# A change to a kernel

A Trainium2 kernel in raw Bass. Each change is traced through the code before it is run; then its result is given, and at the end why.

## The inputs

From the reference program:

~~~python
kernel_name = 'mk_gnn_resnorm_d1_gnn_r64_60270e'
_drawn_inputs = setup_inputs
def setup_inputs(seed: int=0):
    np.random.seed(seed)
    _w = jnp.asarray
    def _rec_inputs():
        import jax
        import jax.numpy as jnp
        _gk = jax.random.key(seed)
        x = -0.000202 + 1 * jax.random.normal(jax.random.fold_in(_gk, 1), (50000, 128), jnp.float32)
        src = jax.random.randint(jax.random.fold_in(_gk, 2), (12500,), 0, 50000, jnp.int32)
        dst = jnp.minimum((50000 * jax.random.uniform(jax.random.fold_in(_gk, 3), (12500,)) ** 2.0).astype(jnp.int32), 49999)
        _o = jnp.argsort(dst, stable=True)
        src = src[_o]
        dst = dst[_o]
        edge_attr_128 = -5.16925e-05 + 1.00005 * jax.random.normal(jax.random.fold_in(_gk, 11), (12500, 128), jnp.float32)
        return (x, src, dst, edge_attr_128)
    x, src, dst, edge_attr_128 = _rec_inputs()
    def _L0_gnn_setup():
        import jax, jax.numpy as jnp
        import numpy as np
        N_NODES = 50000
        N_EDGES = 12500
        X_DIM = 128
        HID = 128
        IN_CH = X_DIM + HID
        OUT_CH = 128
        key = jax.random.key(seed)
        ks = jax.random.split(key, 10)
        x = jax.random.normal(ks[0], (N_NODES, X_DIM), dtype=jnp.float32)
        edge_index = jax.random.randint(ks[1], (2, N_EDGES), 0, N_NODES, dtype=jnp.int64)
        edge_attr = jax.random.normal(ks[2], (N_EDGES, HID), dtype=jnp.float32)
        def lin(k, fan_in, fan_out):
            k1, k2 = jax.random.split(k)
            bound = 1.0 / np.sqrt(fan_in)
            W = jax.random.uniform(k1, (fan_in, fan_out), minval=-bound, maxval=bound, dtype=jnp.float32)
            b = jax.random.uniform(k2, (fan_out,), minval=-bound, maxval=bound, dtype=jnp.float32)
            return (W, b)
        W0, b0 = lin(ks[3], IN_CH, HID)
        W2, b2 = lin(ks[4], HID, HID)
        W3, b3 = lin(ks[5], HID, OUT_CH)
        return {'x': x, 'edge_index': edge_index, 'edge_attr': edge_attr, 'W0': W0, 'b0': b0, 'W2': W2, 'b2': b2, 'W3': W3, 'b3': b3}
    _L0_gnn_all = _L0_gnn_setup()
    _L0_gnn_in = {k: v for k, v in _L0_gnn_all.items() if k in ('W0', 'b0', 'W2', 'b2', 'W3', 'b3')}
    del _L0_gnn_all
    return {'x': x, 'src': src, 'dst': dst, 'edge_attr_128': edge_attr_128, 'L0_gnn_W0': _L0_gnn_in['W0'], 'L0_gnn_b0': _L0_gnn_in['b0'], 'L0_gnn_W2': _L0_gnn_in['W2'], 'L0_gnn_b2': _L0_gnn_in['b2'], 'L0_gnn_W3': _L0_gnn_in['W3'], 'L0_gnn_b3': _L0_gnn_in['b3']}
def setup_inputs(seed=0):
    import zlib
    import numpy as np
    out = dict(_drawn_inputs(seed))
    spreads = {}
    factors = {'L0_gnn_b0': 5.114}
    for name, (base, spread) in spreads.items():
        noise = np.random.default_rng([zlib.crc32(name.encode()), seed]).standard_normal(out[name].shape)
        drawn = base * np.exp(spread * noise) if base else spread * noise
        out[name] = jnp.asarray(drawn.astype(out[name].dtype))
    for name, factor in factors.items():
        out[name] = (out[name] * factor).astype(out[name].dtype)
    return out
~~~

## The kernel

This version passes the check below. Parts that the changes do not touch are left out, as marked.

~~~python
from contextlib import ExitStack
import concourse.bass as bass
from concourse import mybir
ALU = mybir.AluOpType
ACT = mybir.ActivationFunctionType
AX_X = mybir.AxisListType.X
F32 = mybir.dt.float32
BF16 = mybir.dt.bfloat16
I32 = mybir.dt.int32
P = 128
J = 4
EP = 125
DIG = 256
UNIT = 5
NPAY = 4
EPS = 1e-5
ROUND = 12582912.0
SKIP = 65536.0
def gnn_resnorm(nc, x, src, attr, W0, b0, W2, b2, W3, b3, key_rows, x_rows, out):
    N, F = x.shape
    E = src.shape[0]
    assert F == P and E % (EP * J) == 0 and N < DIG * DIG and N < SKIP
    EC = E // EP
    ROWS = J * P
    COLS = J * EP
    ND = -(-N // ROWS)
    NE = EC // J
    NI = ND + NE
    SLOTS = 4
    PASS = EC // UNIT
    LAG = 4
    STEPS = PASS + LAG
    HEAD = 4
    AT_PASS = (HEAD, HEAD + STEPS)
    AT_KEYS = HEAD + 2 * STEPS
    AT_SUMS = AT_KEYS + 4
    AT_GATHER = AT_SUMS + NE - 1
    KEY_PARTS = 5
    AHEAD = 2
    LOOP_GATHER = (ND - 1 - AHEAD - AT_GATHER) // 4
    MID = AT_GATHER + 4 * LOOP_GATHER
    GATHER_END = AT_GATHER + NE - 1
    AT_EDGES = -(-(ND + 5) // 4) * 4
    LOOP_EDGES = (NI - AHEAD - AT_EDGES) // 4
    STEPS_END = NI + 5
    HALF = 16
    BLOCK = P // HALF
    BLOCKS = -(-EC // BLOCK)
    assert PASS % 4 == 0 and LAG == 4 and (NE - 1) % 4 == 0 and EC % UNIT == 0 and HALF * HALF == DIG
    assert MID <= GATHER_END <= AT_EDGES and GATHER_END - NE + 1 + AHEAD < ND
    with ExitStack() as ctx:
        def sb(name, shape, dt=F32):
            return ctx.enter_context(nc.sbuf_tensor(name, shape, dt))
        def psum(name):
            return ctx.enter_context(nc.psum_tensor(name, [P, J * P], F32))
        def sem(name):
            return ctx.enter_context(nc.semaphore(name))
# ... lines 58 to 91 left out
        before = sb("before", [P, P], BF16)
# ... lines 93 to 98 left out
        with ExitStack() as sorting:
            def sb_sort(name, shape, dt=F32):
                return sorting.enter_context(nc.sbuf_tensor(name, shape, dt))
# ... lines 102 to 121 left out
        half_sum = sb("half_sum", [P, HALF])
        digit_sum = sb("digit_sum", [P, DIG])
        totals = sb("totals", [P, DIG])
        start = sb("start", [P, DIG])
        start_i = sb("start_i", [P, 3, DIG], I32)
        start_b = sb("start_b", [P, 2, 2, DIG], BF16)
        picked = sb("picked", [P, 2, DIG])
        pos = sb("pos", [P, EC])
        quot = sb("quot", [P, EC])
        pos_col = sb("pos_col", [P, EC])
        pos_row = sb("pos_row", [P, EC])
        key = sb("key", [P, EC + 1])
        key_i = sb("key_i", [P, EC], I32)
        edge_f = sb("edge_f", [P, EC])
        edge_i = sb("edge_i", [P, EC], I32)
        dup = sb("dup", [P, EC])
        target = sb("target", [P, EC])
        target_i = sb("target_i", [P, EC], I32)
        keyT = sb("keyT", [P, EP])
        keyB = sb("keyB", [P, E])
        attr_sb = sb("attr_sb", [P, SLOTS, J, P])
        same = sb("same", [P, 2 * J, EP])
        lastT = sb("lastT", [P, EC])
        last_w = sb("last_w", [P, P])
        carry = sb("carry", [P, 2, COLS])
        attr_idx = sb("attr_idx", [P, SLOTS, J], I32)
        x_idx = sb("x_idx", [P, SLOTS, J], I32)
        out_idx = sb("out_idx", [P, SLOTS, J], I32)
        xg_sb = sb("xg_sb", [P, 2, J * P])
        x_sb = sb("x_sb", [P, SLOTS, J * P])
        xT = sb("xT", [P, SLOTS, J * P])
        e1 = sb("e1", [P, 2, J * P])
        e2 = sb("e2", [P, 2, J * P])
        m1 = sb("m1", [P, 2, J * P])
        m2 = sb("m2", [P, 2, J * P])
        h1 = sb("h1", [P, 2, J * P])
        h2 = sb("h2", [P, 2, J * P])
        sq = sb("sq", [P, J, P])
        ssq = sb("ssq", [P, 2, J])
        var_eps = sb("var_eps", [P, 2, J])
        rstd = sb("rstd", [P, 2, J])
        o_sb = sb("o_sb", [P, SLOTS, J * P])
        weights_loaded = sem("weights_loaded")
        src_loaded = sem("src_loaded")
        consts_made = sem("consts_made")
        dve_chain = sem("dve_chain")
        pool_waits = sem("pool_waits")
        sp_waits = sem("sp_waits")
        setup_mm = sem("setup_mm")
        b3_ready = sem("b3_ready")
        biases_ready = sem("biases_ready")
        onehot_ready = sem("onehot_ready")
        tables_cleared = sem("tables_cleared")
        nibbles_ready = sem("nibbles_ready")
        blocks_counted = sem("blocks_counted")
        digits_folded = sem("digits_folded")
        hist_done = sem("hist_done")
        start_ready = sem("start_ready")
        rank_ready = sem("rank_ready")
        rank_free = sem("rank_free")
        place_known = sem("place_known")
        col_ready = sem("col_ready")
        pay_act = sem("pay_act")
        pay_pool = sem("pay_pool")
        pay_last_ready = sem("pay_last_ready")
        place_free = sem("place_free")
        permuted = sem("permuted")
        pay_ready = sem("pay_ready")
        key_ready = sem("key_ready")
        key_mm = sem("key_mm")
        keyT_ready = sem("keyT_ready")
        keys_stored = sem("keys_stored")
        keyB_loaded = sem("keyB_loaded")
        index_ready = sem("index_ready")
        attr_idx_ready = sem("attr_idx_ready")
        attr_loaded = [sem(f"attr_loaded{k}") for k in range(SLOTS)]
        same_ready = sem("same_ready")
        same_free = sem("same_free")
        sum_ready = sem("sum_ready")
        last_ready = sem("last_ready")
        last_mm = sem("last_mm")
        last_w_ready = sem("last_w_ready")
        carry_ready = sem("carry_ready")
        x_loaded = [sem(f"x_loaded{k}") for k in range(SLOTS)]
        x_gathered = [sem(f"x_gathered{k}") for k in range(2)]
        x_stashed = [sem(f"x_stashed{k}") for k in range(2)]
        x_idx_ready = sem("x_idx_ready")
        xT_ps_ready = sem("xT_ps_ready")
        xT_ready = sem("xT_ready")
        l1_ready = sem("l1_ready")
        exp1_ready = sem("exp1_ready")
        min1_ready = sem("min1_ready")
        h1_ready = sem("h1_ready")
        l2_ready = sem("l2_ready")
        exp2_ready = sem("exp2_ready")
        min2_ready = sem("min2_ready")
        h2_ready = sem("h2_ready")
        z_ready = sem("z_ready")
        ssq_ready = sem("ssq_ready")
        var_ready = sem("var_ready")
        var_by_pool = sem("var_by_pool")
        rstd_ready = sem("rstd_ready")
        o_ready = sem("o_ready")
        stored = [sem(f"stored{k}") for k in range(SLOTS)]
        scattered = [sem(f"scattered{k}") for k in range(SLOTS)]
        DENSE_ON = [len(range(k, ND, SLOTS)) for k in range(SLOTS)]
        def at_least(eng, semaphore, const, reg=0):
            if isinstance(reg, int):
                if const + reg > 0:
                    eng.wait_ge(semaphore, const + reg)
            else:
                assert const >= 0, const
                eng.wait_ge(semaphore, reg + const)
        def carried_at_least(eng, carrier, semaphore, const, reg=0):
            at_least(eng, semaphore, const, reg)
            if not isinstance(reg, int):
                eng.sem_inc(carrier, 1)
        def cut(ap, const, reg, size):
            if isinstance(reg, int):
                return ap[:, const + reg:const + reg + size]
            return ap[:, bass.ds(reg + const, size)]
        def times(reg, k):
            return reg * k
        def in_pass(batch):
            return 0 <= batch < PASS
        def in_sort(s):
            return AT_PASS[0] <= s < AT_KEYS
        def is_edge(c):
            return c >= ND
        def item_in(c):
            return 0 <= c < NI
        def cols(c):
            return COLS if is_edge(c) else ROWS
        def rows(c):
            return slice(0, EP if is_edge(c) else P)
        def none(*_):
            return []
        def walk(eng, step, hist=none, sort_batch=none, finish=none, first=none, keys=none, before_sums=none, sums=none, middle=none,
                 gather=none, after_gather=none, last=none):
            for c in range(HEAD):
                step(c, 0, 0, hist(c))
            for n in range(2):
                finish(n)
                for t in range(LAG):
                    step(AT_PASS[n] + t, 0, 0, sort_batch(n, t, 0))
                with eng.Fori(0, (PASS - LAG) // 4) as m:
                    for u in range(4):
                        t = LAG + u
                        step(AT_PASS[n] + t, m * 4, m, sort_batch(n, t, m * 4))
                for t in range(PASS, STEPS):
                    step(AT_PASS[n] + t, 0, 0, sort_batch(n, t, 0))
            finish(2)
            first()
            for c in range(AT_KEYS, AT_SUMS):
                step(c, 0, 0, keys(c - AT_KEYS))
            before_sums()
            with eng.Fori(0, (NE - 1) // 4 - 1) as m:
                for u in range(4):
                    step(AT_SUMS + u, m * 4, m, sums(u, m * 4))
            for g in range(NE - 5, NE - 1):
                step(AT_SUMS + g, 0, 0, sums(g, 0))
            middle()
            with eng.Fori(0, LOOP_GATHER) as m:
                for u in range(4):
                    step(AT_GATHER + u, m * 4, m, gather(u, m * 4))
            for c in range(MID, AT_EDGES):
                if c == GATHER_END:
                    after_gather()
                if c == ND + 5:
                    last()
                step(c, 0, 0, gather(c - AT_GATHER, 0) if c < GATHER_END else [])
            if GATHER_END == AT_EDGES:
                after_gather()
            if AT_EDGES == ND + 5:
                last()
            with eng.Fori(0, LOOP_EDGES) as m:
                for u in range(4):
                    step(AT_EDGES + u, m * 4, m, [])
            for c in range(AT_EDGES + 4 * LOOP_EDGES, STEPS_END):
                step(c, 0, 0, [])
        def run(parts, beside):
            beside = list(beside)
            for part in parts:
                part()
                if beside:
                    beside.pop(0)()
            for part in beside:
                part()
        block = ctx.enter_context(nc.Block())
        @block.sync
        def _(sp):
            sp.dma_start(src_i[0:EP, :], src.rearrange("(p c) -> p c", p=EP)).then_inc(src_loaded, 16)
            sp.dma_start(w0x[:], W0[0:P, :]).then_inc(weights_loaded, 16)
            sp.dma_start(w0e[:], W0[P:2 * P, :]).then_inc(weights_loaded, 16)
            sp.dma_start(w2[:], W2[:, :]).then_inc(weights_loaded, 16)
            sp.dma_start(w3[:], W3[:, :]).then_inc(weights_loaded, 16)
            for k, b in enumerate((b0, b2, b3)):
                sp.dma_start(b_in[:, k:k + 1], b.rearrange("(p a) -> p a", a=1)).then_inc(weights_loaded, 16)
            def rows_of(ap, c, m):
                if c == ND - 1:
                    part = ap[N - ROWS:N, :]
                elif isinstance(m, int):
                    part = ap[c * ROWS:(c + 1) * ROWS, :]
                else:
                    part = ap[bass.ds(m * (4 * ROWS) + c * ROWS, ROWS), :]
                return part.rearrange("(p j) f -> p (j f)", p=P)
            def x_rows_of(e, r):
                part = x_rows[bass.ds(r * EP + e * EP, EP), :] if not isinstance(r, int) else x_rows[e * EP:(e + 1) * EP, :]
                return part
            def stash(e, r):
                carried_at_least(sp, sp_waits, x_gathered[e % 2], 64 * (e // 2 + 1), times(r, 32))
                sp.dma_start(x_rows_of(e, r), xg_sb[0:EP, e % 2, :]).then_inc(x_stashed[e % 2], 16)
            def load(c, m4, m):
                k = c % SLOTS
                if not item_in(c):
                    return
                carried_at_least(sp, sp_waits, xT_ps_ready, c - SLOTS + 1, m4)
                if not is_edge(c):
                    sp.dma_start(x_sb[:, k, :], rows_of(x, c, m)).then_inc(x_loaded[k], 16)
                else:
                    e = c - ND
                    carried_at_least(sp, sp_waits, x_stashed[e % 2], 16 * (e // 2 + 1), times(m, 32))
                    sp.dma_start(x_sb[0:EP, k, :], x_rows_of(e, m4)).then_inc(x_loaded[k], 16)
            def step(c, m4, m, beside):
                load(c + AHEAD, m4, m)
                i = c - 4
                if 0 <= i < ND:
                    carried_at_least(sp, sp_waits, o_ready, i + 1, m4)
                    if i == ND - 1:
                        sp.wait_ge(stored[(i - 1) % SLOTS], 16 * DENSE_ON[(i - 1) % SLOTS])
                    sp.dma_start(rows_of(out, i, m), o_sb[:, i % SLOTS, :]).then_inc(stored[i % SLOTS], 16)
                for part in beside:
                    part()
            for c in range(AHEAD):
                load(c, 0, 0)
            def first():
                sp.wait_ge(keyT_ready, 1)
                sp.dma_start(key_rows.rearrange("(c e) -> c e", e=EP), keyT[0:EC, :]).then_inc(keys_stored, 16)
                sp.wait_ge(keys_stored, 16)
                load_keys(0)
            def load_keys(part):
                size = E // KEY_PARTS
                sp.dma_start(keyB[:, part * size:(part + 1) * size],
                             key_rows[part * size:(part + 1) * size].rearrange("(a e) -> a e", a=1).to_broadcast([P, size]))\
                    .then_inc(keyB_loaded, 16)
            def keys(c):
                return [lambda part=part: load_keys(part) for part in (2 * c + 1, 2 * c + 2) if part < KEY_PARTS]
            walk(sp, step, first=first, keys=keys, gather=lambda e, r: [lambda: stash(e, r)], after_gather=lambda: stash(NE - 1, 0))
            for k in range(SLOTS):
                sp.wait_ge(stored[k], 16 * DENSE_ON[k])
        @block.gpsimd
        def _(pool):
# ... lines 374 to 376 left out
            nc.gpsimd.memset(nibble_hot[:], 0.0).then_inc(tables_cleared, 1)
            pool.wait_ge(biases_ready, 1)
            def sort_batch(n, t, r):
                b = t - 3
                if not in_pass(b):
                    return []
                def one(u):
                    def do():
                        c = UNIT * b + u
                        done = n * EC + c
                        if u == 0:
                            carried_at_least(pool, pool_waits, pay_pool, done, times(r, UNIT))
                            nc.gpsimd.tensor_copy(pay_last[0:EP, :], cut(pay[0:EP, NPAY - 1, :], c, times(r, UNIT), UNIT))\
                                .then_inc(pay_last_ready, 1)
                            carried_at_least(pool, pool_waits, pay_last_ready, n * PASS + b + 1, r)
                        carried_at_least(pool, pool_waits, col_ready, done + 1, times(r, UNIT))
                        carried_at_least(pool, pool_waits, place_free, done + 1, times(r, UNIT))
                        nc.gpsimd.tensor_scalar(col_pay[0:EP, UNIT * (b % 2) + u, NPAY - 1, :],
                                                col_hot[0:EP, UNIT * (b % 4) + u, :],
                                                pay_last[0:EP, u:u + 1], None, ALU.mult).then_inc(pay_pool, 1)
                    return do
                return [one(u) for u in range(UNIT)]
            def gather_attr(g, r):
                gp = g % SLOTS
                carried_at_least(pool, pool_waits, same_free, 2 * J + J * (g - SLOTS + 1), times(r, J))
                carried_at_least(pool, pool_waits, attr_idx_ready, g + 1, r)
                for j in range(J):
                    nc.gpsimd.indirect_dma_start(
                        out=attr_sb[0:EP, gp, j, :], out_offset=None, in_=attr[:, :],
                        in_offset=bass.IndirectOffsetOnAxis(ap=attr_idx[0:EP, gp, j:j + 1], axis=0),
                    ).then_inc(attr_loaded[gp], 16)
            def gather_x(e, r):
                gp = e % 2
                carried_at_least(pool, pool_waits, x_stashed[gp], 16 * (e // 2), times(r, 8))
                carried_at_least(pool, pool_waits, x_idx_ready, e + 1, r)
                for j in range(J):
                    nc.gpsimd.indirect_dma_start(
                        out=xg_sb[0:EP, gp, j * P:(j + 1) * P], out_offset=None, in_=x[:, :],
                        in_offset=bass.IndirectOffsetOnAxis(ap=x_idx[0:EP, e % SLOTS, j:j + 1], axis=0),
                    ).then_inc(x_gathered[gp], 16)
            def scatter_out(c, m4, m):
                k = c % SLOTS
                e = c - ND
                carried_at_least(pool, pool_waits, o_ready, c + 1, m4)
                for j in range(J):
                    nc.gpsimd.indirect_dma_start(
                        out=out[:, :], out_offset=bass.IndirectOffsetOnAxis(ap=out_idx[0:EP, k, j:j + 1], axis=0),
                        in_=o_sb[0:EP, k, j * P:(j + 1) * P], in_offset=None,
                        bounds_check=N - 1, oob_is_err=False,
                    ).then_inc(scattered[k], 16)
            def step(c, m4, m, beside):
                for part in beside:
                    part()
                if item_in(c - 5) and is_edge(c - 5):
                    scatter_out(c - 5, m4, m)
                if item_in(c - 3):
                    i = c - 3
                    q = rows(i)
                    if in_sort(c):
                        carried_at_least(pool, pool_waits, ssq_ready, i + 1, m4)
                        nc.gpsimd.tensor_scalar(var_eps[q, i % 2, :], ssq[q, i % 2, :], EPS, None, ALU.add).then_inc(var_by_pool, 1)
                        at_least(pool, var_by_pool, i + 1 - (HEAD - 3), m4)
                    else:
                        at_least(pool, var_ready, i + 1 - (2 * STEPS if c >= AT_KEYS else 0), m4)
                    carried_at_least(pool, pool_waits, o_ready, i - 1, m4)
                    nc.gpsimd.tensor_tensor(rstd[q, i % 2, :], var_eps[q, i % 2, :], neg_half[q, :], ALU.pow)\
                        .then_inc(rstd_ready, 1)
            def finish(n):
                if n < 2:
                    pool.wait_ge(pay_ready, n + 1)
            def first():
                gather_attr(0, 0)
                gather_attr(1, 0)
            def last():
                for k in range(SLOTS):
                    pool.wait_ge(stored[k], 16 * DENSE_ON[k])
            walk(pool, step, finish=finish, first=first, last=last,
                 sort_batch=sort_batch,
                 sums=lambda g, r: [lambda: gather_attr(g + 2, r)] if g + 2 < NE else [],
                 middle=lambda: gather_x(0, 0),
                 gather=lambda e, r: [lambda: gather_x(e + 1, r)])
            for k in range(SLOTS):
                pool.wait_ge(scattered[k], 64 * len([i for i in range(ND, NI) if i % SLOTS == k]))
        @block.tensor
        def _(pe):
            T = nc.tensor
            def small_products():
                pe.sem_inc(place_free, 2 * UNIT)
                pe.sem_inc(same_free, 2 * J)
                pe.sem_inc(sum_ready, 2)
                pe.wait_ge(weights_loaded, 16 * 7)
                pe.wait_ge(b3_ready, 1)
                T.matmul(l1_ps[:, 0:1], w2[:], minus_one[:], start=True, stop=True)
                T.matmul(l2_ps[:, 0:1], center[:], b_in[:, 2:3], start=True, stop=False)
                T.matmul(l2_ps[:, 0:1], w3c[:], minus_one[:], start=False, stop=True).then_inc(setup_mm, 1)
                pe.wait_ge(b3_ready, 2)
                T.matmul(z_ps[0][:, 0:1], w0x[:], bias_x[:], start=True, stop=True).then_inc(setup_mm, 1)
                pe.wait_ge(biases_ready, 1)
                for k in range(2):
                    mm = T.transpose(z_ps[k][0:3, 0:P], bias_parts[:, k, :], ident[:])
                mm.then_inc(setup_mm, 1)
                pe.wait_ge(biases_ready, 2)
            def clear(bank, first):
                return T.matmul(bank[0:EP, :], ones[0:EP, 0:EP], zeros_b[0:EP, :], start=first, stop=not first,
                                skip_group_check=True)
            def hist(c):
                n = c // 2
                bank = rank_ps[n]
                def count_blocks():
                    pe.wait_ge(nibbles_ready, n + 1)
                    for g in range(BLOCKS):
                        mm = T.matmul(bank[:, 0:P], nibble_hot[0:EP, 0, g * P:(g + 1) * P], nibble_hot[0:EP, 1, g * P:(g + 1) * P],
                                      start=(g == 0), stop=(g == BLOCKS - 1))
                    mm.then_inc(blocks_counted, 1)
                def total():
                    pe.wait_ge(digits_folded, n + 1)
                    T.matmul(bank[0:EP, 0:DIG], ones_f[:, 0:EP], digit_sum[:], start=True, stop=True).then_inc(hist_done, 1)
                return [count_blocks if c % 2 == 0 else total]
            def sort_batch(n, t, r):
                reg = times(r, UNIT)
# ... lines 497 to 506 left out
                def place(u):
                    b = t - 4
                    done = n * EC + UNIT * b + u
                    at_least(pe, pay_act, done + 1, reg)
                    at_least(pe, pay_pool, done + 1, reg)
                    T.matmul(perm_ps[0:EP, 0:NPAY * EC], row_hot[0:EP, UNIT * (b % 4) + u, :],
                             col_pay[0:EP, UNIT * (b % 2) + u, :, :].rearrange("p k c -> p (k c)"),
                             start=False, stop=False, skip_group_check=True).then_inc(place_free, 1)
                def piece(u):
                    if in_pass(t - 1):
                        rank(u)
                    if in_pass(t - 4):
                        place(u)
                return [lambda u=u: piece(u) for u in range(UNIT)]
            def finish(n):
                if n > 0:
# ... lines 523 to 533 left out
            def first():
                pe.wait_ge(key_ready, 1)
                T.matmul(rank_ps[0][0:EP, 0:EC], next_row[0:EP, 0:EP], key[0:EP, 0:EC], start=True, stop=False)
                T.matmul(rank_ps[0][0:EP, 0:EC], next_col[0:EP, 0:EP], key[0:EP, 1:EC + 1],
                         start=False, stop=True).then_inc(key_mm, 1)
                T.transpose(perm_ps[0:EC, 0:EP], key[0:EP, 0:EC], ident[0:EP, 0:EP]).then_inc(key_mm, 1)
                pe.wait_ge(index_ready, 1)
            def sums(g, r):
                def one(j):
                    def do():
                        if j == 0:
                            at_least(pe, attr_loaded[g % SLOTS], 64 * (g // SLOTS + 1), times(r, 64 // SLOTS))
                            at_least(pe, sum_ready, g + 1, r)
                        at_least(pe, same_ready, J * g + j + 1, times(r, J))
                        T.matmul(rank_ps[g % 2][:, j * EP:(j + 1) * EP], attr_sb[0:EP, g % SLOTS, j, :],
                                 same[0:EP, J * (g % 2) + j, :],
                                 start=(j == 0), stop=(j == J - 1), skip_group_check=True).then_inc(same_free, 1)
                    return do
                return [one(j) for j in range(J)]
            def middle():
                for part in sums(NE - 1, 0):
                    part()
                pe.wait_ge(last_ready, 1)
                T.matmul(perm_ps[0:EC, 0:P], lastT[:], w0e[:], start=True, stop=True).then_inc(last_mm, 1)
            def add_bias(ps, k, n, done):
                T.matmul(ps, bias_rows[0:3, k, :], ones_row[0:3, 0:n], start=False, stop=True).then_inc(done, 1)
# ... lines 560 to 576 left out
            def turn(c, m4, m):
                q = EP if is_edge(c) else P
                at_least(pe, x_loaded[c % SLOTS], 16 * (c // SLOTS + 1), times(m, 16))
                at_least(pe, xT_ready, c, m4)
                for j in range(J):
                    mm = T.transpose(xT_ps[:, j * q:(j + 1) * q], x_sb[0:q, c % SLOTS, j * P:(j + 1) * P],
                                     ident[0:q, 0:q])
                mm.then_inc(xT_ps_ready, 1)
            def layer2(c, m4):
                n = cols(c)
                at_least(pe, h1_ready, c + 1, m4)
                at_least(pe, h2_ready, c, m4)
                if in_sort(c + 2):
                    T.matmul(l2_ps[:, 0:n], w2[:], h1[:, c % 2, 0:n], start=True, stop=False)
                    add_bias(l2_ps[:, 0:n], 1, n, l2_ready)
                else:
                    T.matmul(l2_ps[:, 0:n], w2[:], h1[:, c % 2, 0:n], start=True, stop=True).then_inc(l2_ready, 1)
            def layer3(c, m4):
                q = EP if is_edge(c) else P
                at_least(pe, h2_ready, c + 1, m4)
                at_least(pe, o_ready, c - 1, m4)
                for j in range(J):
                    z = z_ps[c % 2][0:q, j * P:(j + 1) * P]
                    T.matmul(z, xT[:, c % SLOTS, j * q:(j + 1) * q], center[:], start=True, stop=False)
                    mm = T.matmul(z, h2[:, c % 2, j * q:(j + 1) * q], w3c[:], start=False, stop=True)
                mm.then_inc(z_ready, 1)
            def step(c, m4, m, beside):
                parts = []
                if item_in(c - 1):
                    parts.append(lambda: layer1(c - 1, m4, m))
                if item_in(c):
                    parts.append(lambda: turn(c, m4, m))
                if item_in(c - 2):
                    parts.append(lambda: layer2(c - 2, m4))
                if item_in(c - 3):
                    parts.append(lambda: layer3(c - 3, m4))
                run(parts, beside)
            small_products()
            walk(pe, step, hist=hist, sort_batch=sort_batch, finish=finish, first=first, sums=sums, middle=middle)
        @block.scalar
        def _(act):
            A = nc.scalar
            def sort_batch(n, t, r):
                b = t - 3
                if not in_pass(b):
                    return []
                def one(u):
                    def do():
                        c = UNIT * b + u
                        at_least(act, col_ready, n * EC + c + 1, times(r, UNIT))
                        at_least(act, place_free, n * EC + c + 1, times(r, UNIT))
                        for k in range(NPAY - 1):
                            paid = A.activation(col_pay[0:EP, UNIT * (b % 2) + u, k, :],
                                                col_hot[0:EP, UNIT * (b % 4) + u, :], ACT.Copy,
                                                scale=cut(pay[0:EP, k, :], c, times(r, UNIT), 1))
                        paid.then_inc(pay_act, 1)
                    return do
                return [one(u) for u in range(UNIT)]
            def finish(n):
                if n < 2:
                    act.wait_ge(pay_ready, n + 1)
            def copy_sums(g, r):
                def do():
                    at_least(act, same_free, 2 * J + J * (g + 1), times(r, J))
                    A.copy(cut(sumT[:, :], COLS * g, times(r, COLS), COLS), rank_ps[g % 2][:, 0:COLS]).then_inc(sum_ready, 1)
                return [list] * (J + 1) + [do]
            def turned(c, m4):
                n = cols(c)
                at_least(act, xT_ps_ready, c + 1, m4)
                at_least(act, z_ready, c - SLOTS + 1, m4)
                A.activation(xT[:, c % SLOTS, 0:n], xT_ps[:, 0:n], ACT.Identity, bias=bias_x[:, 0:1]).then_inc(xT_ready, 1)
            def exp(c, m4, ps, ready, bias, e, free, done):
                n = cols(c)
                at_least(act, ready, c + 1, m4)
                at_least(act, free, c - 1, m4)
                A.activation(e[:, c % 2, 0:n], ps[:, 0:n], ACT.Exp, bias=bias[:, 0:1]).then_inc(done, 1)
            def squares(c, m4):
                q = rows(c)
                at_least(act, z_ready, c + 1, m4)
                at_least(act, rstd_ready, c - 1, m4)
                at_least(act, ssq_ready, c, m4)
                for j in range(J):
                    t = A.activation(sq[q, j, :], z_ps[c % 2][q, j * P:(j + 1) * P], ACT.Square,
                                     scale=float(P) ** -0.5, accum_out=ssq[q, c % 2, j:j + 1])
                t.then_inc(ssq_ready, 1)
            def variance(c, m4):
                q = rows(c)
                at_least(act, ssq_ready, c + 1, m4)
                A.activation(var_eps[q, c % 2, :], ssq[q, c % 2, :], ACT.Identity, bias=eps[q, 0:1]).then_inc(var_ready, 1)
            def step(c, m4, m, beside):
                parts = []
                if item_in(c - 1):
                    parts.append(lambda: exp(c - 1, m4, l1_ps, l1_ready, minus_one if in_sort(c) else bias1, e1,
                                             h1_ready, exp1_ready))
                if item_in(c):
                    parts.append(lambda: turned(c, m4))
                if item_in(c - 2):
                    parts.append(lambda: exp(c - 2, m4, l2_ps, l2_ready, minus_one if in_sort(c) else bias2, e2,
                                             h2_ready, exp2_ready))
                if item_in(c - 3):
                    parts.append(lambda: squares(c - 3, m4))
                    if not in_sort(c):
                        parts.append(lambda: variance(c - 3, m4))
                run(parts, beside)
            act.wait_ge(biases_ready, 1)
            walk(act, step, finish=finish, sort_batch=sort_batch, sums=copy_sums,
                 middle=lambda: copy_sums(NE - 1, 0)[-1]())
        @block.vector
        def _(dve):
            chain = [0]
            def link(ins):
                chain[0] += 1
                ins.then_inc(dve_chain, 1)
                dve.wait_ge(dve_chain, chain[0])
            V = nc.vector
# ... lines 692 to 744 left out
            def digits():
                dve.wait_ge(src_loaded, 16)
                V.tensor_scalar(digit_i[0:EP, 0, :], src_i[0:EP, :], 8, None, ALU.logical_shift_right)
                link(V.tensor_scalar(digit_i[0:EP, 1, :], src_i[0:EP, :], DIG - 1, None, ALU.bitwise_and))
                link(V.tensor_copy(pay[0:EP, 0:2, 0:EC], digit_i[0:EP, :, :]))
            def make_onehot(d, const, reg, slot):
                V.tensor_scalar(onehot[0:EP, slot, :], count[0:EP, :], cut(pay[0:EP, d, :], const, reg, 1), None,
                                ALU.is_equal).then_inc(onehot_ready, 1)
            def hist(c):
# ... lines 754 to 766 left out
                def fold():
                    dve.wait_ge(blocks_counted, n + 1)
                    link(V.tensor_tensor(block_sum[:], rank_ps[n][:, 0:P], same_block[:], ALU.mult))
                    link(V.reduce_sum(half_sum[:], block_sum[:].rearrange("p (k v) -> p v k", v=HALF), AX_X))
                    V.tensor_tensor(digit_sum[:].rearrange("p (a v) -> p a v", v=HALF),
                                    half_sum[:].rearrange("p (a v) -> p a v", a=1).to_broadcast([P, HALF, HALF]),
                                    same_half[:].rearrange("p (a v) -> p a v", v=HALF), ALU.mult).then_inc(digits_folded, 1)
                return [nibbles if c % 2 == 0 else fold]
            def starts():
                for n in range(2):
# ... lines 777 to 786 left out
            def sort_batch(n, t, r):
# ... lines 788 to 791 left out
                def digit(u):
                    if not in_pass(t):
                        return
                    c = UNIT * t + u
                    at_least(dve, rank_ready, ranked + c - 6, reg)
                    make_onehot(1 - n, c, reg, c % (2 * UNIT))
                def extract(u):
                    if not in_pass(t - 1 if u >= 0 else t - 2):
                        return
                    c = UNIT * (t - 1) + u
                    at_least(dve, rank_ready, ranked + c + 2, reg)
                    V.scalar_tensor_tensor(out=picked[0:EP, c % 2, :], in0=rank_ps[c % 2][0:EP, 0:DIG], scalar=0.0,
                                           in1=onehot[0:EP, c % (2 * UNIT), :], op0=ALU.add, op1=ALU.mult,
                                           accum_out=cut(pos[0:EP, :], c, reg, 1)).then_inc(rank_free, 1)
                def quotient():
                    if not in_pass(t - 2):
                        return
                    at_least(dve, rank_free, n * EC + old + UNIT + 1, reg)
                    V.tensor_scalar(cut(quot[0:EP, :], old, reg, UNIT), cut(pos[0:EP, :], old, reg, UNIT),
                                    1.0 / EP, -(EP // 2) / EP, ALU.mult, ALU.add).then_inc(place_known, 1)
                def column():
                    if not in_pass(t - 2):
                        return
                    at_least(dve, place_known, known + 1, r3)
                    V.tensor_scalar(cut(pos_col[0:EP, :], old, reg, UNIT), cut(quot[0:EP, :], old, reg, UNIT),
                                    ROUND, ROUND, ALU.add, ALU.subtract).then_inc(place_known, 1)
                def row():
                    if not in_pass(t - 2):
                        return
                    at_least(dve, place_known, known + 2, r3)
                    V.scalar_tensor_tensor(out=cut(pos_row[0:EP, :], old, reg, UNIT), in0=cut(pos_col[0:EP, :], old, reg, UNIT),
                                           scalar=-float(EP), in1=cut(pos[0:EP, :], old, reg, UNIT),
                                           op0=ALU.mult, op1=ALU.add).then_inc(place_known, 1)
                def hots(u):
                    if not in_pass(t - 2):
                        return
                    if u == 0:
                        at_least(dve, place_known, known + 3, r3)
                    at_least(dve, place_free, n * EC + old + u - 2 * UNIT + 1, reg)
                    slot = UNIT * ((t - 2) % 4) + u
                    V.tensor_scalar(row_hot[0:EP, slot, :], count[0:EP, 0:EP], cut(pos_row[0:EP, :], old + u, reg, 1), None,
                                    ALU.is_equal)
                    V.tensor_scalar(col_hot[0:EP, slot, :], count[0:EP, 0:EC], cut(pos_col[0:EP, :], old + u, reg, 1), None,
                                    ALU.is_equal).then_inc(col_ready, 1)
                return [lambda: (extract(-1), digit(0), quotient(), digit(1), column()),
                        lambda: (extract(0), row(), digit(2), hots(0)),
                        lambda: (extract(1), hots(1)),
                        lambda: (extract(2), digit(3), hots(2)),
                        lambda: (extract(3), digit(4), hots(3), hots(4))]
            def finish(n):
                if n == 0:
                    starts()
                    dve.sem_inc(pay_ready, 1)
                else:
                    dve.wait_ge(permuted, n)
                    V.tensor_copy(pay[0:EP, :, 0:EC], perm_ps[0:EP, 0:NPAY * EC].rearrange("p (k c) -> p k c", k=NPAY))\
                        .then_inc(pay_ready, 1)
                dve.wait_ge(pay_ready, n + 1)
            def attr_indices(g, r):
                gp = g % SLOTS
                at_least(dve, attr_loaded[gp], 64 * (g // SLOTS), times(r, 64 // SLOTS))
                V.tensor_copy(attr_idx[0:EP, gp, :], cut(edge_i[0:EP, :], J * g, times(r, J), J)).then_inc(attr_idx_ready, 1)
            def x_indices(e, r):
                at_least(dve, x_gathered[e % 2], 64 * (e // 2 - 1), times(r, 32))
                V.tensor_copy(x_idx[0:EP, e % SLOTS, :], cut(key_i[0:EP, :], J * e, times(r, J), J)).then_inc(x_idx_ready, 1)
            def gather(e, r):
                return [list] * 3 + [lambda: x_indices(e + 2, r)] if e + 2 < NE else []
            def first():
                V.scalar_tensor_tensor(out=edge_f[0:EP, :], in0=pay[0:EP, 2, 0:EC], scalar=float(EC),
                                       in1=pay[0:EP, 3, 0:EC], op0=ALU.mult, op1=ALU.add)
                V.scalar_tensor_tensor(out=key[0:EP, 0:EC], in0=pay[0:EP, 0, 0:EC], scalar=float(DIG),
                                       in1=pay[0:EP, 1, 0:EC], op0=ALU.mult, op1=ALU.add).then_inc(key_ready, 1)
                dve.wait_ge(key_ready, 1)
                V.tensor_copy(key_i[0:EP, :], key[0:EP, 0:EC])
                V.tensor_copy(edge_i[0:EP, :], edge_f[0:EP, :])
                dve.wait_ge(key_mm, 2)
                V.tensor_copy(keyT[0:EC, :], perm_ps[0:EC, 0:EP]).then_inc(keyT_ready, 1)
                link(V.tensor_tensor(dup[0:EP, :], key[0:EP, 0:EC], rank_ps[0][0:EP, 0:EC], ALU.is_equal))
                link(V.scalar_tensor_tensor(out=target[0:EP, :], in0=dup[0:EP, :], scalar=SKIP, in1=key[0:EP, 0:EC],
                                            op0=ALU.mult, op1=ALU.add))
                V.tensor_copy(target_i[0:EP, :], target[0:EP, :]).then_inc(index_ready, 1)
                dve.wait_ge(index_ready, 1)
                for g in range(3):
                    attr_indices(g, 0)
            def before_sums():
                dve.wait_ge(keyB_loaded, 16 * KEY_PARTS)
                for part in sums(-1, 0):
                    part()
            def sums(g, r):
                def one(j):
                    def do():
                        c = J * (g + 1) + j
                        at_least(dve, same_free, c + 1, times(r, J))
                        V.tensor_scalar(same[0:EP, c % (2 * J), :], cut(keyB[0:EP, :], EP * c, times(r, J * EP), EP),
                                        cut(key[0:EP, :], c, times(r, J), 1), None, ALU.is_equal).then_inc(same_ready, 1)
                    return do
                return [one(j) for j in range(J)] + ([lambda: attr_indices(g + 3, r)] if 0 <= g < NE - 3 else [])
            def middle():
                x_indices(0, 0)
                x_indices(1, 0)
                dve.wait_ge(sum_ready, NE + 2)
                last = sumT[:, :].rearrange("p (c e) -> p c e", e=EP)[:, :, EP - 1]
                V.tensor_copy(lastT[:], last).then_inc(last_ready, 1)
                dve.wait_ge(last_ready, 1)
                V.memset(last, 0.0)
                dve.wait_ge(last_mm, 1)
                V.tensor_copy(last_w[0:EC, :], perm_ps[0:EC, 0:P]).then_inc(last_w_ready, 1)
            def elu(s, c, m4, ps, bias, neg_bias, e, exp_ready, mn, min_ready, h, used, done):
                n = cols(c)
                at_least(dve, exp_ready, c + 1, m4)
                if in_sort(s):
                    at_least(dve, used, c - 1, m4)
                    V.scalar_tensor_tensor(out=h[:, c % 2, 0:n], in0=e[:, c % 2, 0:n], scalar=1.0, in1=ps[:, 0:n],
                                           op0=ALU.min, op1=ALU.max).then_inc(done, 1)
                    return
                at_least(dve, done, c - 1, m4)
                V.tensor_scalar(mn[:, c % 2, 0:n], e[:, c % 2, 0:n], 1.0, bias[:, 0:1], ALU.min, ALU.add).then_inc(min_ready, 1)
                at_least(dve, min_ready, c + 1 - (2 * STEPS if s >= AT_KEYS else 0), m4)
                at_least(dve, used, c - 1, m4)
                V.scalar_tensor_tensor(out=h[:, c % 2, 0:n], in0=ps[:, 0:n], scalar=neg_bias[:, 0:1],
                                       in1=mn[:, c % 2, 0:n], op0=ALU.max, op1=ALU.add).then_inc(done, 1)
            def carries(c, m4, m):
                e = c - ND
                at_least(dve, l1_ready, c - 1, m4)
                if c == ND:
                    dve.wait_ge(last_w_ready, 1)
                V.tensor_scalar(carry[0:EC, c % 2, :], cut(keyB[0:EC, :], e * COLS, times(m, 4 * COLS), COLS),
                                keyT[0:EC, EP - 1:EP], None, ALU.is_equal).then_inc(carry_ready, 1)
            def normalise(c, m4, m):
# ... lines 921 to 923 left out
                if is_edge(c):
# ... lines 925 to 927 left out
                    V.tensor_copy(out_idx[0:EP, k, :], cut(target_i[0:EP, :], (c - ND) * J, times(m, 4 * J), J))
                else:
                    at_least(dve, stored[k], 16 * (c // SLOTS), times(m, 16))
                V.tensor_tensor(o_sb[q, k, :].rearrange("p (j f) -> p j f", j=J),
# ... lines 932 to 934 left out
            def step(c, m4, m, beside):
                def first_layer():
                    if item_in(c) and is_edge(c):
                        carries(c, m4, m)
                    if item_in(c - 1):
                        elu(c, c - 1, m4, l1_ps, bias1, neg_bias1, e1, exp1_ready, m1, min1_ready, h1, l2_ready, h1_ready)
                def second_layer():
                    if item_in(c - 4):
                        normalise(c - 4, m4, m)
                    if item_in(c - 2):
                        elu(c, c - 2, m4, l2_ps, bias2, neg_bias2, e2, exp2_ready, m2, min2_ready, h2, z_ready, h2_ready)
                run([list, first_layer, second_layer], beside)
            constants()
            biases()
            digits()
            walk(dve, step, hist=hist, sort_batch=sort_batch, finish=finish, first=first, before_sums=before_sums,
                 sums=sums, middle=middle, gather=gather)
_INS = ['x', 'src', 'edge_attr_128', 'L0_gnn_W0', 'L0_gnn_b0', 'L0_gnn_W2', 'L0_gnn_b2', 'L0_gnn_W3', 'L0_gnn_b3']
def kernel(**inputs):
# ... lines 954 to 959 left out
    for name in _INS:
        a = _np.ascontiguousarray(inputs[name])
        arrays[f"in_{name}_dram"] = a
        args.append(nc.dram_tensor(f"in_{name}_dram", a.shape, _mybir.dt.from_np(a.dtype), kind="ExternalInput").ap())
    key_rows = nc.dram_tensor("key_rows_dram", inputs['src'].shape, _mybir.dt.float32, kind="Internal").ap()
    out = nc.dram_tensor("out_0_dram", inputs['x'].shape, _mybir.dt.float32, kind="ExternalOutput").ap()
    x_rows = nc.dram_tensor('x_rows_dram', (inputs['src'].shape[0] // J, J * inputs['x'].shape[1]), _mybir.dt.float32, kind='Internal').ap()
# ... lines 967 to 970 left out
~~~

## The check

Each version is built for the chip and then run in the instruction-level simulator with its race detector on. The run must end, and the outputs must be finite and agree with the reference within bounds. A version can fail by a data race, a semaphore race, a deadlock, NaN or inf, wrong values, a read of memory that it has not written, or a refusal by the build. The simulator fills memory that was never written with NaN and refuses most reads of bytes that still belong to an earlier tile. The race detector takes semaphore waits and drains, with what follows from them, as order. Queue order serves between TensorE's matmuls and transposes, except in the row-tile case below; on another engine it does not order a compute instruction's write after an earlier compute instruction's read, whatever the distance. It also counts as data races, when nothing orders them, two engines on one PSUM bank and 32-partition quadrant, reads included; two matmuls from different row tiles of one tiling mode into one bank and quadrant; and two Pool instructions in which different Q7 cores both read or both write the same 16 partitions, the cores being counted from each operand's start partition. A wait on an engine's compute instruction covers its earlier compute instructions. Most reads of SBUF or PSUM bytes last written under another tensor's name are refused, padding included.

## Change 1, to the kernel above

~~~diff
--- before.py
+++ after.py
@@ -147,7 +147,7 @@
         attr_idx = sb("attr_idx", [P, SLOTS, J], I32)
         x_idx = sb("x_idx", [P, SLOTS, J], I32)
         out_idx = sb("out_idx", [P, SLOTS, J], I32)
-        xg_sb = sb("xg_sb", [P, 2, J * P])
+        xg_sb = sb("xg_sb", [P, SLOTS, J * P])
         x_sb = sb("x_sb", [P, SLOTS, J * P])
         xT = sb("xT", [P, SLOTS, J * P])
         e1 = sb("e1", [P, 2, J * P])
@@ -203,8 +203,8 @@
         last_w_ready = sem("last_w_ready")
         carry_ready = sem("carry_ready")
         x_loaded = [sem(f"x_loaded{k}") for k in range(SLOTS)]
-        x_gathered = [sem(f"x_gathered{k}") for k in range(2)]
-        x_stashed = [sem(f"x_stashed{k}") for k in range(2)]
+        x_gathered = [sem(f"x_gathered{k}") for k in range(SLOTS)]
+        x_stashed = [sem(f"x_stashed{k}") for k in range(SLOTS)]
         x_idx_ready = sem("x_idx_ready")
         xT_ps_ready = sem("xT_ps_ready")
         xT_ready = sem("xT_ready")
@@ -329,8 +329,8 @@
                 part = x_rows[bass.ds(r * EP + e * EP, EP), :] if not isinstance(r, int) else x_rows[e * EP:(e + 1) * EP, :]
                 return part
             def stash(e, r):
-                carried_at_least(sp, sp_waits, x_gathered[e % 2], 64 * (e // 2 + 1), times(r, 32))
-                sp.dma_start(x_rows_of(e, r), xg_sb[0:EP, e % 2, :]).then_inc(x_stashed[e % 2], 16)
+                carried_at_least(sp, sp_waits, x_gathered[e % SLOTS], 64 * (e // SLOTS + 1), times(r, 64 // SLOTS))
+                sp.dma_start(x_rows_of(e, r), xg_sb[0:EP, e % SLOTS, :]).then_inc(x_stashed[e % SLOTS], 16)
             def load(c, m4, m):
                 k = c % SLOTS
                 if not item_in(c):
@@ -340,7 +340,7 @@
                     sp.dma_start(x_sb[:, k, :], rows_of(x, c, m)).then_inc(x_loaded[k], 16)
                 else:
                     e = c - ND
-                    carried_at_least(sp, sp_waits, x_stashed[e % 2], 16 * (e // 2 + 1), times(m, 32))
+                    carried_at_least(sp, sp_waits, x_stashed[e % SLOTS], 16 * (e // SLOTS + 1), times(m, 16))
                     sp.dma_start(x_sb[0:EP, k, :], x_rows_of(e, m4)).then_inc(x_loaded[k], 16)
             def step(c, m4, m, beside):
                 load(c + AHEAD, m4, m)
@@ -406,12 +406,12 @@
                         in_offset=bass.IndirectOffsetOnAxis(ap=attr_idx[0:EP, gp, j:j + 1], axis=0),
                     ).then_inc(attr_loaded[gp], 16)
             def gather_x(e, r):
-                gp = e % 2
-                carried_at_least(pool, pool_waits, x_stashed[gp], 16 * (e // 2), times(r, 8))
+                gp = e % SLOTS
+                carried_at_least(pool, pool_waits, x_stashed[gp], 16 * (e // SLOTS), times(r, 16 // SLOTS))
                 carried_at_least(pool, pool_waits, x_idx_ready, e + 1, r)
                 for j in range(J):
                     nc.gpsimd.indirect_dma_start(
-                        out=xg_sb[0:EP, gp, j * P:(j + 1) * P], out_offset=None, in_=x[:, :],
+                        out=xg_sb[0:EP, e % SLOTS, j * P:(j + 1) * P], out_offset=None, in_=x[:, :],
                         in_offset=bass.IndirectOffsetOnAxis(ap=x_idx[0:EP, e % SLOTS, j:j + 1], axis=0),
                     ).then_inc(x_gathered[gp], 16)
             def scatter_out(c, m4, m):
@@ -445,16 +445,15 @@
                 if n < 2:
                     pool.wait_ge(pay_ready, n + 1)
             def first():
-                gather_attr(0, 0)
-                gather_attr(1, 0)
+                for g in range(3):
+                    gather_attr(g, 0)
             def last():
                 for k in range(SLOTS):
                     pool.wait_ge(stored[k], 16 * DENSE_ON[k])
             walk(pool, step, finish=finish, first=first, last=last,
                  sort_batch=sort_batch,
-                 sums=lambda g, r: [lambda: gather_attr(g + 2, r)] if g + 2 < NE else [],
-                 middle=lambda: gather_x(0, 0),
-                 gather=lambda e, r: [lambda: gather_x(e + 1, r)])
+                 sums=lambda g, r: [lambda: gather_attr(g + 3, r) if g + 3 < NE else gather_x(g + 3 - NE, 0)],
+                 gather=lambda e, r: [lambda: gather_x(e + 2, r)] if e + 2 < NE else [])
             for k in range(SLOTS):
                 pool.wait_ge(scattered[k], 64 * len([i for i in range(ND, NI) if i % SLOTS == k]))
         @block.tensor
@@ -852,10 +851,16 @@
                 at_least(dve, attr_loaded[gp], 64 * (g // SLOTS), times(r, 64 // SLOTS))
                 V.tensor_copy(attr_idx[0:EP, gp, :], cut(edge_i[0:EP, :], J * g, times(r, J), J)).then_inc(attr_idx_ready, 1)
             def x_indices(e, r):
-                at_least(dve, x_gathered[e % 2], 64 * (e // 2 - 1), times(r, 32))
+                at_least(dve, x_gathered[e % SLOTS], 64 * (e // SLOTS), times(r, 64 // SLOTS))
                 V.tensor_copy(x_idx[0:EP, e % SLOTS, :], cut(key_i[0:EP, :], J * e, times(r, J), J)).then_inc(x_idx_ready, 1)
+            def next_indices(g, r):
+                if 0 <= g < NE - SLOTS:
+                    attr_indices(g + SLOTS, r)
+                elif g == NE - SLOTS:
+                    for e in range(3):
+                        x_indices(e, 0)
             def gather(e, r):
-                return [list] * 3 + [lambda: x_indices(e + 2, r)] if e + 2 < NE else []
+                return [list] * 3 + [lambda: x_indices(e + 3, r)] if e + 3 < NE else []
             def first():
                 V.scalar_tensor_tensor(out=edge_f[0:EP, :], in0=pay[0:EP, 2, 0:EC], scalar=float(EC),
                                        in1=pay[0:EP, 3, 0:EC], op0=ALU.mult, op1=ALU.add)
@@ -871,24 +876,24 @@
                                             op0=ALU.mult, op1=ALU.add))
                 V.tensor_copy(target_i[0:EP, :], target[0:EP, :]).then_inc(index_ready, 1)
                 dve.wait_ge(index_ready, 1)
-                for g in range(3):
+                for g in range(SLOTS):
                     attr_indices(g, 0)
             def before_sums():
-                dve.wait_ge(keyB_loaded, 16 * KEY_PARTS)
+                dve.wait_ge(keyB_loaded, 16)
                 for part in sums(-1, 0):
                     part()
             def sums(g, r):
                 def one(j):
                     def do():
                         c = J * (g + 1) + j
+                        if c == J * 2:
+                            dve.wait_ge(keyB_loaded, 16 * KEY_PARTS)
                         at_least(dve, same_free, c + 1, times(r, J))
                         V.tensor_scalar(same[0:EP, c % (2 * J), :], cut(keyB[0:EP, :], EP * c, times(r, J * EP), EP),
                                         cut(key[0:EP, :], c, times(r, J), 1), None, ALU.is_equal).then_inc(same_ready, 1)
                     return do
-                return [one(j) for j in range(J)] + ([lambda: attr_indices(g + 3, r)] if 0 <= g < NE - 3 else [])
+                return [one(j) for j in range(J)] + [lambda: next_indices(g, r)]
             def middle():
-                x_indices(0, 0)
-                x_indices(1, 0)
                 dve.wait_ge(sum_ready, NE + 2)
                 last = sumT[:, :].rearrange("p (c e) -> p c e", e=EP)[:, :, EP - 1]
                 V.tensor_copy(lastT[:], last).then_inc(last_ready, 1)
~~~

### Trace

1. The diff, in order.
- `xg_sb` goes from 2 to `SLOTS` = 4 buffers, +4096 bytes per partition.
- `x_gathered` and `x_stashed` go from 2 to 4 semaphores each.
- SP `stash` and the edge branch of `load`: slots `e % SLOTS` and new counts.
- Pool `gather_x`: slot and `x_stashed` count.
- Pool `first`, `sums`, `middle`, `gather`: attr gathers three ahead, x gathers two ahead, `middle` removed.
- DVE `x_indices`, new `next_indices`, `gather`, `first`, `middle`: indices are made earlier.
- DVE `before_sums` waits `keyB_loaded` at 16 instead of 80; the 80 wait moves into `sums` at c == 8.

2. Constants: ND = 98, NE = 25, NI = 123, EC = 100, AT_KEYS = 52, AT_SUMS = 56, AT_GATHER = 80, LOOP_GATHER = 3, MID = 92, GATHER_END = AT_EDGES = 104, LOOP_EDGES = 4. The sums loop makes 5 trips of 4 (g = 0..19), then g = 20..23 unrolled. `gather` covers e = 0..11 in a loop and 12..23 unrolled.

3. Space and names. The added 4 KiB cannot be set against a formed total, since many allocations are left out. The two `xg_sb` slots that are new are written by gathers 2 and 3 on `[0:EP]` before `stash` reads the same partitions. Four more semaphores leave the printed list below the 256 on the core, of which some are reserved.

4. Are all attr gathers still issued once, in order? `first` gives 0, 1, 2. Trip m = 0 gives 3..6, m = 4 gives 19..22, g = 20 and 21 give 23 and 24. g = 22 and 23 take the other branch: `gather_x(0, 0)` and `gather_x(1, 0)`. Inside the loop g is at most 3, so the Python test never picks the wrong branch. Complete.

5. Are attr slots safe? `gather_attr(4)` at g = 1 waits `same_free` >= 8 + 4 = 12, which is PE's initial 8 plus the four matmuls of group 0, the last readers of slot 0. Gather 24 waits 8 + 84 = 92, after group 20. The index tile: DVE makes 0..3 in `first`, and `attr_indices(4)` at g = 0 waits `attr_loaded[0]` >= 64, so all four DMAs of gather 0 have ended. At g = 20 index 24 waits 64*6 = 384, gather 20 finished. Overwriting is ordered.

6. Can this cycle? Pool at sums g waits for PE group g-1, issued in the previous PE step, and for index g+3, made by DVE at g-1. That DVE copy waits for gather g-1, issued by Pool at g-4. PE group g-1 needs same masks from DVE at g-2 and copy g-3 from ScalarE. `rstd` for older items comes from earlier Pool steps. Every edge points backwards, so no cycle appears in these lines.

7. x indices. At g = 21 `next_indices` makes 0, 1, 2, each waiting for 0, in three different slots. `gather(0)` makes 3. `x_indices(4)` waits `x_gathered[0]` >= 64, gather 0 complete. In the loop r = 4m adds `r * 16` = 64m, one gather of four DMAs per trip. The last, 24, comes from e = 21 and waits 384, six earlier gathers in slot 0. Matching.

8. x gathers. Gather step e issues e+2: 2..13 in the loop, 14..24 after it, none at e = 23. Gather 4 waits `x_stashed[0]` >= 16; at r = 4 the value is 32 for gather 8. Gather 24 waits 96, stash 20. `x_idx_ready` >= e+1 is supplied one DVE step earlier. The slot's bytes are therefore drained before reuse.

9. Stash and reload. `stash(e, r)` waits `64 * (e // 4 + 1)` plus 16r; stash 24 waits 448 on slot 0, which has seven gathers (0, 4, ..., 24). Reload of edge 8 in the edge loop, m = 0, waits 16*3 = 48 on `x_stashed[0]`, stashes 0, 4, 8. Each trip adds 16. Two stashes on one semaphore are never both in flight, because gather e+4 waits for stash e and stash e+4 waits for that gather. These waits have one set of increments each.

10. Removed Pool `middle`: it held only `gather_x(0, 0)`, now at g = 22. DVE's `middle` lost `x_indices(0)` and `(1)`, now at g = 21, before Pool's need. The rest of it keeps its `sum_ready` and `last_mm` waits.

11. The `keyB` wait. SP issues `load_keys(0)` in `first`, then `keys(0)` issues parts 1 and 2 in step 52, and `keys(1)` parts 3 and 4 in step 53. All five do `.then_inc(keyB_loaded, 16)`. DVE now does `dve.wait_ge(keyB_loaded, 16)` and reads `keyB` columns 0..499 in `sums(-1, 0)`. Part 0 covers columns 0..2499, so the question is whether 16 names part 0.

12. Does anything make part 0 finish before part 1 is issued? Between them SP runs `load(54)`, waiting `xT_ps_ready`, and the store of item 48, waiting `o_ready`. Neither follows from `keyB_loaded`, and SP never waits on that semaphore. Parts 0 and 1 can be in flight together, as can later parts.

13. The Trainium skill's DMA page ("Why a DMA increments its semaphore by 16 and not by 1") states that a DMA's engines post their increments independently, and that two DMAs in flight on one semaphore can meet a wait before the first has landed. It also says completion is not FIFO per issuing engine. So, if nothing else orders part 0 before DVE's wait, 16 may be made up of increments from part 1, or a mix. The wait at 80 was immune, since 80 requires all five. Could DVE reach the wait before part 1 is issued? No: DVE arrives after its steps 52..55, whose `exp2_ready` wait needs the load of item 55, and SP issues that load in step 53, after part 1.

14. Does the later wait repair it? `if c == J * 2` is at g = 1, j = 0, after masks c = 0..7 have read columns 0..999. It protects columns from 1000 on, not those early reads. Without an order from elsewhere, part 0's write against those reads is also unordered; the root would be the ambiguous count.

15. Weighing. The slot rotation, the gather schedule and the index counts agree. The intermediate wait of 16 on a semaphore shared by five unordered DMAs is independent of data and present on every build. The forecast is a semaphore race on `keyB_loaded`, with a data race on `keyB` as its companion.

Verdict before the run: it fails with a semaphore race (chance of passing: 9 in 100).

### Result

The version passed the check.

## Why change 1 passed

A near version failed with a semaphore race:

~~~text
SemaphoreRace: SP (I-493) waits for semaphore $148 x_gathered0 >= 64, which can be met by Pool (I-1676) (incremented it to 16), Pool (I-1679) (incremented it to 32), Pool (I-1682) (incremented it to 48), Pool (I-1685) (incremented it to 64) and also by Pool (I-1722) (incremented it to 80), Pool (I-1725) (incremented it to 96), Pool (I-1728) (incremented it to 112), Pool (I-1731) (incremented it to 128): on hardware the wait may pass after either.
~~~

From that version to this one (the hunks that bear on the fault; 2 others are left out):

~~~diff
--- before.py
+++ after.py
@@ -204,6 +204,6 @@
         carry_ready = sem("carry_ready")
         x_loaded = [sem(f"x_loaded{k}") for k in range(SLOTS)]
-        x_gathered = [sem(f"x_gathered{k}") for k in range(2)]
-        x_stashed = [sem(f"x_stashed{k}") for k in range(2)]
+        x_gathered = [sem(f"x_gathered{k}") for k in range(SLOTS)]
+        x_stashed = [sem(f"x_stashed{k}") for k in range(SLOTS)]
         x_idx_ready = sem("x_idx_ready")
         xT_ps_ready = sem("xT_ps_ready")
@@ -330,6 +330,6 @@
                 return part
             def stash(e, r):
-                carried_at_least(sp, sp_waits, x_gathered[e % 2], 64 * (e // 2 + 1), times(r, 32))
-                sp.dma_start(x_rows_of(e, r), xg_sb[0:EP, e % SLOTS, :]).then_inc(x_stashed[e % 2], 16)
+                carried_at_least(sp, sp_waits, x_gathered[e % SLOTS], 64 * (e // SLOTS + 1), times(r, 64 // SLOTS))
+                sp.dma_start(x_rows_of(e, r), xg_sb[0:EP, e % SLOTS, :]).then_inc(x_stashed[e % SLOTS], 16)
             def load(c, m4, m):
                 k = c % SLOTS
@@ -407,6 +407,6 @@
                     ).then_inc(attr_loaded[gp], 16)
             def gather_x(e, r):
-                gp = e % 2
-                carried_at_least(pool, pool_waits, x_stashed[gp], 16 * (e // 2 - 1), times(r, 8))
+                gp = e % SLOTS
+                carried_at_least(pool, pool_waits, x_stashed[gp], 16 * (e // SLOTS), times(r, 16 // SLOTS))
                 carried_at_least(pool, pool_waits, x_idx_ready, e + 1, r)
                 for j in range(J):
~~~

The riskiest reuse is an x slot: a count must not be reachable from a later gather whose increments are ordered neither after the wait nor after the increments that it counted. `gather_x` waits `x_stashed[gp]` at `16 * (e // SLOTS)`. Gather 4 therefore needs 16, that is stash 0, and SP issues stash 0 only after its wait for `x_gathered[0]` at 64. Gather 4's increments come after that wait. Gather 24 needs 96, six stashes.

The near version had four buffers but two counters. Its `16 * (e // 2 - 1)` gives 0 for gather 2, so gathers 0 and 2 could both be in flight on `x_gathered0`. That fits the message: SP's wait for 64 can be met by increments to 16..64 and also by 80..128. The message does not name the gathers, but each gather adds 64 in four DMAs, and with two counters the first two gathers on `x_gathered0` are 0 and 2. Rule, from the message and the DMA page: a counter shared by DMAs in flight, whose increments nothing orders, does not identify one of them.

`keyB_loaded` at 16 passed too. In the printed code part 1 is issued with no wait for part 0's completion. No run shows the reason. An increment that the wait did not count is safe when it is ordered after the wait or after the increments that the wait counted; neither is shown here for parts 1 to 4. One queue alone does not put a later load's write after an earlier load's write. The DMA page denies completion in issue order for the chip ("not FIFO per issuing engine"). Whether masks 0..7 ever read stale `keyB` on a chip is not run.

The trace in hindsight. Step 15 went wrong. Step 13 took the DMA page's rule about completion, which holds for the chip, and step 15 made it a finding of the checker, "present on every build", for the "intermediate wait of 16 on a semaphore shared by five unordered DMAs". The trace never asked how the checker orders five plain loads issued by one SP queue. The printed check does not state that rule, so step 13 did not support a near-certain verdict. The data race on `keyB` that step 15 forecast as a companion, from the order that step 14 took to be missing, was not reported either.

The printed code does show that the early masks need only part 0: columns 0..999 lie inside its 2500, and `if c == J * 2` restores the wait for 80 before column 1000. Steps 11 and 14 had those numbers right. The slot counts in steps 5 and 7 to 9 recount correctly, and step 9 closes the fault of the near version. The trace's one suspicion, the low `keyB` wait, is in the passing version.

To carry over. When a change adds buffers for DMAs in flight, check that each shared counter's next increments are ordered after the wait for the previous count or after the increments that it counted. For a wait lowered to part of a run of loads on one queue, check what else orders the counted loads before the wait.
